# A change to a kernel

A Trainium2 kernel in raw Bass. Each change is traced through the code before it is run; then its result is given, and at the end why.

## The inputs

From the reference program:

~~~python
kernel_name = 'mk_gnn_ffn_d4_gnn_r32_3b1894'
~~~

The reference program's inputs, by name, type and shape:

~~~text
x: float32 [256, 768]
src: int32 [8192]
dst: int32 [8192]
edge_type_34: int32 [8192]
L0_gnn_W1: float32 [768, 6144]
L0_gnn_a_src1: float32 [8, 768]
L0_gnn_a_dst1: float32 [8, 768]
L0_gnn_b1: float32 [6144]
L0_gnn_W2: float32 [6144, 768]
L0_gnn_a_src2: float32 [1, 768]
L0_gnn_a_dst2: float32 [1, 768]
L0_gnn_b2: float32 [768]
L0_ffn_fc1_w: float32 [96, 768]
L0_ffn_fc1_b: float32 [96]
L0_ffn_fc2_w: float32 [768, 96]
L0_ffn_fc2_b: float32 [768]
L0_ffn_gate_pair: float32 [6, 2, 768]
L0_ffn_atom_in_w: float32 [5, 96, 768]
L0_ffn_atom_in_b: float32 [5, 96]
L0_ffn_atom_out_w: float32 [5, 768, 96]
L0_ffn_atom_out_b: float32 [5, 768]
L0_ffn_balance_bias: float32 [6, 2]
L1_gnn_W1: float32 [768, 6144]
L1_gnn_a_src1: float32 [8, 768]
L1_gnn_a_dst1: float32 [8, 768]
L1_gnn_b1: float32 [6144]
L1_gnn_W2: float32 [6144, 768]
L1_gnn_a_src2: float32 [1, 768]
L1_gnn_a_dst2: float32 [1, 768]
L1_gnn_b2: float32 [768]
L1_ffn_W1: float32 [512, 768]
L1_ffn_b1: float32 [512]
L1_ffn_W2: float32 [768, 512]
L1_ffn_b2: float32 [768]
L1_ffn_Wo: float32 [768, 768]
L1_ffn_bo: float32 [768]
L1_ffn_gamma: float32 [768]
L1_ffn_beta: float32 [768]
L2_gnn_W: float32 [768, 768]
L2_gnn_b: float32 [768]
L2_ffn_router_w: float32 [768, 8]
L2_ffn_router_b: float32 [8]
L2_ffn_w1: float32 [8, 768, 64]
L2_ffn_w2: float32 [8, 768, 64]
L2_ffn_w3: float32 [8, 64, 768]
L3_gnn_W_rel: float32 [34, 768, 768]
L3_gnn_W_root: float32 [768, 768]
L3_gnn_b_rgcn: float32 [768]
L3_gnn_W_gcn: float32 [768, 768]
L3_gnn_b_gcn: float32 [768]
L3_ffn_Wr: float32 [768, 8]
L3_ffn_br: float32 [8]
L3_ffn_W1: float32 [8, 768, 96]
L3_ffn_b1: float32 [8, 96]
L3_ffn_W2: float32 [8, 96, 768]
L3_ffn_b2: float32 [8, 768]
L3_ffn_ln_g: float32 [768]
L3_ffn_ln_b: float32 [768]
~~~

## The kernel

This version passes the check below. Parts that the changes do not touch are left out, as marked.

~~~python
from contextlib import ExitStack, contextmanager
import numpy as np
import concourse.bass as bass
from concourse import mybir
FP32 = mybir.dt.float32
BF16 = mybir.dt.bfloat16
FP32R = mybir.dt.float32r
INT32 = mybir.dt.int32
UINT32 = mybir.dt.uint32
ALU = mybir.AluOpType
ACT = mybir.ActivationFunctionType
AX = mybir.AxisListType
P = 128
N = 256
M = N // P
D = 768
K = D // P
E = 8192
ET = E // P
G = 4
HEADS = 8
REL = 34
HALF = D // 2
NONE = -1.0e30
LN_EPS = 1e-5
DUMP = REL * N
ROWS = DUMP + 2 * N
NCLS, ATOMS, FH = 6, 5, 96
INNER = 512
# ... lines 30 to 32 left out
    def __init__(self, eng, sem):
        self.eng, self.sem, self.base, self.n = eng, sem, 0, 0
    def __call__(self, ins):
        ins.then_inc(self.sem, 1)
        self.n += 1
        self.eng.wait_ge(self.sem, self.base + self.n)
    @contextmanager
    def loop(self, first, last, each):
        before = self.n
        with self.eng.Fori(first, last) as i:
            self.base, self.n = (i - first) * each + before, 0
            yield i
            assert self.n == each, self.n
        self.base, self.n = 0, before + (last - first) * each
def gnn_ffn_kernel(nc, t):
    ctx = ExitStack()
    with ctx:
        def sb(name, shape, dt=FP32):
            return ctx.enter_context(nc.sbuf_tensor(name, shape, dt))
        def sem(name):
            return ctx.enter_context(nc.semaphore(name))
# ... lines 54 to 59 left out
        h_hi = sb("h_hi", [P, M, D], FP32R)
# ... lines 61 to 64 left out
        h_sb = z_b[:, :, :].rearrange("p (m a) n -> p m (a n)", m=M)
# ... lines 66 to 89 left out
        osrc = sb("osrc", [P, G, N], BF16)
        kdiag = sb("kdiag", [P, G, P])
        same = sb("same", [P, G, P], BF16)
# ... lines 93 to 96 left out
        rows = sb("rows", [P, G, N])
# ... lines 98 to 129 left out
        def batches(buf):
            return buf[:, 0:G * N].bitcast(BF16).rearrange("p (a g n) -> p a g n", a=2, g=G)
        all_src, all_dst = batches(spare), batches(a_bc[:, :, :].rearrange("p a n -> p (a n)"))
        hrow = prob[0:FH + 1, 0, :]
        bank = [ctx.enter_context(nc.psum_tensor(f"bank{i}", [P, 512], FP32)) for i in range(8)]
        table = nc.dram_tensor("table", (ROWS, N), FP32, kind="Internal").ap()
# ... lines 136 to 139 left out
        ld_x, ld_edge, ld_const = sem("ld_x"), sem("ld_edge"), sem("ld_const")
# ... lines 141 to 146 left out
        e_hot, e_used, e_cnt, e_mask = sem("e_hot"), sem("e_used"), sem("e_cnt"), sem("e_mask")
        b_hot, b_key, b_same, b_tri, b_first, b_rows, b_kept = [sem("b_" + s) for s in ("hot", "key", "same", "tri", "first", "rows", "kept")]
# ... lines 149 to 153 left out
        h_mm, h_kept, h_high, h_low = sem("h_mm"), sem("h_kept"), sem("h_high"), sem("h_low")
# ... lines 155 to 167 left out
        C_GAT, C_FFN0, C_FFN1, C_GCN2, C_FFN2, C_ROOT, C_REL, C_GCN3, C_FFN3 = (0, 20), 18, 38, 41, 42, 45, 46, 80, 81
        def nth(c):
            return c - 1 if c < C_GAT[1] else c - 3
        NTH_GAT = (0, 18)
        SHAPES = {C_FFN0: (P, (3, 3), (ATOMS + 1) * FH), C_FFN0 + 1: (FH + 1, (3, 3), D), C_FFN1: (P, (3, 3), INNER),
                  C_FFN1 + 1: (P, (3, 1), D), C_FFN2: (P, (3, 3), INNER), C_FFN2 + 1: (P, (3, 3), INNER),
                  C_FFN2 + 2: (P, (3, 1), D), C_FFN3 + 1: (HID3 + 1, (3, 3), D), C_FFN3 + 2: (HID3 + 1, (1, 1), D)}
        WHOLE = (P, (3, 3), D)
        def used(c):
            return c + 3
        NCONST = 7
        LD_MID = {1: 16 * 3, 2: 16 * 6, 3: 16 * 11}
        def row_tiles(dram, n):
            return dram.rearrange("(k p) n -> p k n", p=n)
        def flat(ap):
            return ap.rearrange("p a b -> p (a b)")
        NODE_BANKS = [[(3, 0, 512, 0), (5, 0, 256, 512)], [(6, 0, 512, 0), (7, 0, 256, 512)]]
        SUM_BANKS = [[(0, 0, 512, 0), (2, 0, 256, 512)], [(1, 0, 512, 0), (2, 256, 512, 512)]]
        HT3 = [[flat(ap[0:HID3 + 1, 2 * j:2 * j + 2, :]) for ap in (hid_hi, hid_lo)] for j in range(3)] + \
              [[ap[0:HID3 + 1, 0, 0:512] for ap in (h_hi, h_lo)]]
        ZT = [flat(ap[0:FH + 1, 2:6, :])[:, 0:ATOMS * P] for ap in (hid_hi, hid_lo)]
        REL_A = [alpha, prob]
        REL_T = [(hid_hi, hid_lo), (xT_hi, xT_lo)]
        block = ctx.enter_context(nc.Block())
        @block.sync
        def _(sp):
            sp.dma_start(x_sb[:, :, :], row_tiles(t["x"], P)).then_inc(ld_x, 16)
            for j, name in enumerate(("src", "dst", "edge_type_34")):
                sp.dma_start(edge_i[:, j, :], t[name]).then_inc(ld_edge, 16)
            def load(n, dram, shape=WHOLE):
                rows_, tiles, cols = shape
                for p in range(2):
                    sp.wait_ge(w_high[p], n)
                    sp.wait_ge(w_low[p], n)
                    sp.dma_start(w_in[0:rows_, p, 0:tiles[p], 0:cols],
                                 row_tiles(dram, rows_)[:, p * tiles[0]:p * tiles[0] + tiles[p], :]).then_inc(w_full[p], 16)
            def load_chunk(c, dram):
                load(nth(c), dram, SHAPES.get(c, WHOLE))
            def gat(layer):
                w1, w2, n0 = t[f"L{layer}_gnn_W1"], t[f"L{layer}_gnn_W2"], NTH_GAT[layer]
                load(n0 + 1, w1[:, 0:D])
                if layer == 0:
                    sp.wait_ge(zeroed, 1)
                    sp.dma_start(table.rearrange("(p t) n -> p t n", p=P),
                                 zrow[:, :].unsqueeze(1).to_broadcast([P, ROWS // P, N])).then_inc(cleared, 16)
                with sp.Fori(0, HEADS - 1) as h:
                    load(h * 2 + (n0 + 2), w1[:, bass.ds((h + 1) * D, D)])
                    load(h * 2 + (n0 + 3), w2[bass.ds(h * D, D), :])
                load(n0 + 2 * HEADS, w2[(HEADS - 1) * D:HEADS * D, :])
# ... lines 217 to 239 left out
        def _(pool):
# ... lines 241 to 255 left out
            pool.iota(iota[:, :], pattern=[[1, N]], base=0, channel_multiplier=0,
                      allow_small_or_imprecise_dtypes=True).then_inc(consts, 1)
            pool.iota(pcol[:, :], pattern=[[0, 1]], base=DUMP, channel_multiplier=1,
                      allow_small_or_imprecise_dtypes=True).then_inc(consts, 1)
            pool.iota(iota8[:, :], pattern=[[1, 8]], base=-8, channel_multiplier=0,
                      allow_small_or_imprecise_dtypes=True).then_inc(consts, 1)
            def low(n, half, shape=WHOLE):
                rows_, tiles, cols = shape
                pool.wait_ge(w_high[1], n + 1)
                pool.tensor_tensor(w_lo[0:rows_, half, 3:3 + tiles[1], 0:cols], w_in[0:rows_, 1, 0:tiles[1], 0:cols],
                                   w_hi[0:rows_, half, 3:3 + tiles[1], 0:cols].bitcast(FP32), ALU.subtract).then_inc(w_low[1], 1)
            def low_chunk(c):
                low(nth(c), c % 2, SHAPES.get(c, WHOLE))
            def index(b):
                pool.wait_ge(e_added, b * (16 * G) + 16)
                pool.wait_ge(b_first, b + 1)
                step(pool.tensor_tensor(row_f[:, :], spill[:, bass.ds(b * G, G)], first[:, :], ALU.mult))
                step(pool.tensor_tensor(row_f[:, :], row_f[:, :], key[:, bass.ds(b * G, G)], ALU.add))
                pool.sem_inc(b_turn, 1)
                step(pool.tensor_copy(row_i[:, :], row_f[:, :]))
                pool.sem_inc(b_taken, 1)
            def add(b, g):
                pool.wait_ge(b_kept, b * 2 + (g // 2 + 1))
                pool.wait_ge(e_added, b * (16 * G) + (16 * g + 16))
                pool.sem_inc(b_turn, 1)
                pool.indirect_dma_start(
                    out=table, out_offset=bass.IndirectOffsetOnAxis(ap=row_i[:, g:g + 1], axis=0),
                    in_=rows[:, g, :], in_offset=None, compute_op=ALU.add).then_inc(e_added, 16)
            def batch(b):
                index(b)
                for g in range(G):
                    add(b, g)
            def gat(layer):
                n0, b0 = NTH_GAT[layer], layer * HEADS
                def head(h):
                    low(h * 2 + (n0 + 2), 0)
                    batch(h + (b0 - 1))
                    low(h * 2 + (n0 + 3), 1)
                for half in range(2):
                    low(n0 + 2 + half, half)
                with step.loop(1, HEADS - 1, 3) as h:
                    head(h)
                low(n0 + 2 * HEADS, 1)
                batch(HEADS - 2 + b0)
                batch(HEADS - 1 + b0)
# ... lines 301 to 304 left out
            pool.indirect_dma_start(
                out=table, out_offset=bass.IndirectOffsetOnAxis(ap=dump_i[:, :], axis=0),
                in_=zrow[:, :], in_offset=None, compute_op=ALU.add).then_inc(e_added, 16)
            gat(0)
            low_chunk(C_FFN0)
# ... lines 310 to 320 left out
        def _(pe):
            def mm(out, lhsT, rhs, start=True, stop=True, **kw):
                return pe.matmul(out, lhsT, rhs, start=start, stop=stop, **kw)
            def mm3(outs, lhsT, start, stop, **kw):
                for a in range(2):
                    for out, rhs in outs:
                        for b in range(2 - a):
                            last = mm(out, lhsT[a], rhs[b], start and a + b == 0, stop and a == 1, **kw)
                return last
            def part(hi, lo, *idx):
                return hi[idx], lo[idx]
            def weights(n):
                for p in range(2):
                    pe.wait_ge(w_low[p], n + 1)
            def chunk(c):
                weights(nth(c))
            def seed(banks):
                for b in banks:
                    last = mm(bank[b][:, :], zero[:, 0:P], zero[:, :], True, False, skip_group_check=True)
                return last
            def transposed(i):
                for m in range(M):
                    pe.wait_ge(ln_xn, 2 * i + m + 1)
                    for j in range(3):
                        for k in (2 * j, 2 * j + 1):
                            last = pe.transpose(bank[3 + j][:, (k % 2) * N + m * P:(k % 2) * N + (m + 1) * P],
                                                xn[:, m, k * P:(k + 1) * P], ident[:, :])
                        if m == M - 1:
                            last.then_inc(ln_t, 1)
                pe.wait_ge(ln_low, 3 * i + 3)
            def nodes(m, banks, lhs, rhs):
                n = len(lhs)
                for k in range(n):
                    last = mm3([(bank[b][:, c0:c1], rhs(k, o, o + c1 - c0)) for (b, c0, c1, o) in banks[m]],
                               lhs[k], k == 0, k == n - 1)
                return last
            def add(m, lhs, rhs, end=False):
                n = len(lhs)
                for k in range(n):
                    last = mm3([(bank[b][:, c0:c1], rhs(k, o, o + c1 - c0)) for (b, c0, c1, o) in SUM_BANKS[m]],
                               lhs[k], False, end and k == n - 1, skip_group_check=True)
                return last
            def node_tile(hi, lo, m, ks):
                return [(hi[:, k, m * P:(m + 1) * P], lo[:, k, m * P:(m + 1) * P]) for k in range(ks)]
            def of_w(half, rows_=P):
                return lambda k, c0, c1: (w_hi[0:rows_, half, k, c0:c1], w_lo[0:rows_, half, k, c0:c1])
            def of_h(sm, c0, c1):
                return h_hi[:, sm, c0:c1], h_lo[:, sm, c0:c1]
            def batch_keys(b):
                pe.wait_ge(b_hot, b + 1)
                for g in range(G):
                    last = mm(bank[7][:, g * P:(g + 1) * P], ones[:, :], kdiag[:, g, :])
                last.then_inc(b_key, 1)
            def batch_rows(b, j):
                pe.wait_ge(b_same, b + 1)
                if j == 1:
                    pe.wait_ge(b_kept, b * 2 + 1)
                for g in range(2):
                    last = mm(bank[7][:, g * N:(g + 1) * N], same[:, 2 * j + g, :], osrc[:, 2 * j + g, :])
                last.then_inc(b_rows, 1)
            def spread(u):
                pe.wait_ge(scored, u + 1)
                for m in range(M):
                    last = mm(bank[7][:, m * P:(m + 1) * P], scal[:, m:m + 1].to_broadcast([P, P]), ident[:, :])
                last.then_inc(src_row, 1)
            def turn(u):
                pe.wait_ge(normed, u + 1)
                for sm in range(M):
                    for m in range(M):
                        last = pe.transpose(bank[7][:, sm * N + m * P:sm * N + (m + 1) * P], alpha[:, m, sm * P:(sm + 1) * P], ident[:, :])
                last.then_inc(aT_mm, 1)
            def parts_kept(u):
                pe.wait_ge(aT_low, u + 1)
                pe.wait_ge(h_low, u + 1)
            def gat(layer):
                c0, n0, b0 = C_GAT[layer], NTH_GAT[layer], layer * HEADS
                def up(h, n, first=False):
                    weights(n)
                    for m, banks in ((0, (5, 6)), (1, (3, 4))):
                        if not first:
                            pe.wait_ge(z_kept, (h + HEADS * layer) * 3 + (-2 if m == 0 else 0))
                        if m == 1 and not first:
                            batch_rows(h + (b0 - 1), 0)
                        for k in range(K):
                            if m == 1 and k == K // 2 and not first:
                                batch_rows(h + (b0 - 1), 1)
                            last = mm3([(bank[banks[j]][:, 0:HALF], part(w_hi, w_lo, slice(0, P), 0, k, slice(j * HALF, (j + 1) * HALF)))
                                        for j in range(2)],
                                       part(xT_hi, xT_lo, slice(0, P), k, slice(m * P, (m + 1) * P)), k == 0, k == K - 1)
                        last.then_inc(*((h_mm, 1) if m == 0 else (w_used, 2 if first else 1)))
                def down(h, n, i0, i1, last_head=False):
                    for i in range(i0, i1):
                        m, k = i // K, i % K
                        if m == 0 and k % 2 == 0:
                            pe.wait_ge(hid_low, (h + HEADS * layer) * 3 + (k // 2 + 1))
                        if m == 0 and k % 3 == 0:
                            pe.wait_ge(w_low[k // 3], n + 1)
                        last = mm3([(bank[b][:, c0_:c1], of_w(1)(k, o, o + c1 - c0_)) for (b, c0_, c1, o) in SUM_BANKS[m]],
                                   part(hid_hi, hid_lo, slice(0, P), k, slice(m * P, (m + 1) * P)), False,
                                   last_head and k == K - 1, skip_group_check=True)
                    if i1 == M * K:
                        last.then_inc(w_used, 2 if last_head else 1)
                def attend(h):
                    for j, b in enumerate((5, 3, 4)):
                        for k in (2 * j, 2 * j + 1):
                            for sm in range(M):
                                last = mm3([(bank[b][:, (k % 2) * N:(k % 2 + 1) * N], part(aT_hi, aT_lo, slice(0, P), sm))],
                                           of_h(sm, k * P, (k + 1) * P), sm == 0, sm == M - 1)
                        last.then_inc(att_mm, 1)
                up(0, n0 + 1, True)
                if layer == 0:
                    pe.wait_ge(e_mask, 1)
                seed((0, 1, 2))
                spread(9 * layer)
                turn(9 * layer)
                parts_kept(9 * layer)
                attend(0)
                with pe.Fori(1, HEADS) as h:
                    batch_keys(h + (b0 - 1))
                    up(h, h * 2 + n0)
                    down(h - 1, h * 2 + (n0 + 1), 0, 3)
                    pe.wait_ge(b_kept, h * 2 + 2 * b0)
                    spread(h + 9 * layer)
                    down(h - 1, h * 2 + (n0 + 1), 3, 11)
                    turn(h + 9 * layer)
                    down(h - 1, h * 2 + (n0 + 1), 11, M * K)
                    parts_kept(h + 9 * layer)
                    attend(h)
                batch_keys(HEADS - 1 + b0)
                down(HEADS - 1, n0 + 2 * HEADS, 0, K, True)
                batch_rows(HEADS - 1 + b0, 0)
                down(HEADS - 1, n0 + 2 * HEADS, K, K + K // 2, True)
                batch_rows(HEADS - 1 + b0, 1)
                down(HEADS - 1, n0 + 2 * HEADS, K + K // 2, M * K, True)
                pe.wait_ge(b_kept, 2 * HEADS + 2 * b0)
                spread(HEADS + 9 * layer)
                turn(HEADS + 9 * layer)
                parts_kept(HEADS + 9 * layer)
                for m in range(M):
                    nodes(m, NODE_BANKS, [part(aT_hi, aT_lo, slice(0, P), sm, slice(m * P, (m + 1) * P)) for sm in range(M)],
                          of_h).then_inc(att2_mm, 1)
            pe.wait_ge(consts, NCONST)
            seed((0,)).then_inc(e_used, 2)
            transposed(0)
            with pe.Fori(0, ET // (2 * G)) as i:
                for half in range(2):
                    pe.wait_ge(e_hot, i * 2 + (half + 1))
                    for g in range(G):
                        for m in range(M):
                            last = mm(bank[0][:, m * N:(m + 1) * N], all_dst[:, half, g, m * P:(m + 1) * P], all_src[:, half, g, :],
                                      False, False, skip_group_check=True)
                    last.then_inc(e_used, 1)
            mm(bank[0][:, :], zero[:, 0:P], zero[:, :], False, True, skip_group_check=True).then_inc(e_cnt, 1)
            gat(0)
            transposed(1)
# ... lines 476 to 484 left out
            pe.wait_ge(f_dve[0], 3)
            mm(bank[5][0:FH + 1, 0:2 * NCLS], ones[0:NCLS, 0:FH + 1], flat(wdiag[:, :, :])).then_inc(f_mm[0], 1)
            pe.wait_ge(f_dve[0], 7)
            chunk(C_FFN0 + 1)
# ... lines 489 to 495 left out
            def columns(count, half, hi, lo, ks, first_bank, marks):
                for c in range(count):
                    for k in range(ks):
                        last = mm3([(bank[first_bank + c // 2][:, (c % 2) * N:(c % 2 + 1) * N], part(hi, lo, slice(0, P), k))],
                                   of_w(half)(k, c * P, (c + 1) * P), k == 0, k == ks - 1)
                    if c % 2:
                        last.then_inc(marks[c // 2], 1)
# ... lines 503 to 515 left out
            def gcn(s, half, c):
                chunk(c)
                nodes(0, NODE_BANKS, node_tile(xT_hi, xT_lo, 0, K), of_w(half)).then_inc(g_mm, 1)
                nodes(1, NODE_BANKS, node_tile(xT_hi, xT_lo, 1, K), of_w(half)).then_inc(w_used, 1)
                pe.wait_ge(e_cntT_low, 1)
                pe.wait_ge(g_low, 2 * s + 2)
                for m in range(M):
                    nodes(m, NODE_BANKS, [part(cntT_hi, cntT_lo, slice(0, P), sm, slice(m * P, (m + 1) * P)) for sm in range(M)],
                          of_h).then_inc(g_out, 1)
            def router(s):
                pe.wait_ge(rw_low, s - 1)
                for m in range(M):
                    for k in range(K):
                        last = mm3([(bank[6][:, m * 8:(m + 1) * 8], part(rw_hi, rw_lo, slice(0, P), slice(k * 8, (k + 1) * 8)))],
                                   part(xT_hi, xT_lo, slice(0, P), k, slice(m * P, (m + 1) * P)), k == 0, k == K - 1)
                last.then_inc(f_mm[s], 1)
# ... lines 532 to 558 left out
            def turn_rel(r, half):
                pe.wait_ge(r_norm, r + 1)
                for sm in range(M):
                    for m in range(M):
                        last = pe.transpose(bank[7][:, sm * N + m * P:sm * N + (m + 1) * P], REL_A[half][:, m, sm * P:(sm + 1) * P], ident[:, :])
                last.then_inc(r_t, 1)
            def mean(r):
                pe.wait_ge(r_tlow, r + 1)
                for j in range(3):
                    for k in (2 * j, 2 * j + 1):
                        for sm in range(M):
                            last = mm3([(bank[3 + j][:, (k % 2) * N:(k % 2 + 1) * N], part(aT_hi, aT_lo, slice(0, P), sm))],
                                       of_h(sm, k * P, (k + 1) * P), sm == 0, sm == M - 1)
                    last.then_inc(r_mm, 1)
            def relation(r, half, ahead=True, end=False):
                if ahead:
                    turn_rel(r + 1, 1 - half)
                pe.wait_ge(r_low, r * 3 + 3)
                weights(r + nth(C_REL))
                add(0, node_tile(*REL_T[half], 0, K), of_w(half), end)
                if ahead:
                    mean(r + 1)
                add(1, node_tile(*REL_T[half], 1, K), of_w(half), end).then_inc(w_used, 1)
# ... lines 582 to 612 left out
        def _(act):
            act.dma_start(bias_bc[:, :], t["L0_gnn_b2"].partition_broadcast(P)).then_inc(ld_bias, 16)
            act.dma_start(b1c[:, 0, :], t["L0_gnn_b1"]).then_inc(ld_const, 16)
            act.dma_start(b1c[:, 1, :], t["L1_gnn_b1"]).then_inc(ld_const, 16)
            act.dma_start(bb[:, :], t["L0_ffn_balance_bias"]).then_inc(ld_const, 16)
            act.dma_start(sbias[0:FH, 0:ATOMS + 1], t["ffn0_bias"]).then_inc(ld_const, 16)
            act.dma_start(sbias[:, 6:10], t["L1_ffn_b1"]).then_inc(ld_const, 16)
            act.dma_start(sbias[:, 10:16], t["L1_ffn_b2"]).then_inc(ld_const, 16)
            def row_bc(out, dram, mark):
                act.dma_start(out, dram.partition_broadcast(P)).then_inc(mark, 16)
            def load_heads(layer, h):
                for j, a in enumerate(("a_src1", "a_dst1")):
                    row_bc(a_bc[:, j, :], t[f"L{layer}_gnn_{a}"][bass.ds(h, 1), :].rearrange("a n -> (a n)"), ld_a)
            def load_last(layer):
                for j, a in enumerate(("a_src2", "a_dst2")):
                    row_bc(a_bc[:, j, :], t[f"L{layer}_gnn_{a}"][0, :], ld_a)
            def keep(out, ps, mark, func=ACT.Copy, **kw):
                act.activation(out, ps, func, **kw).then_inc(mark, 1)
            def high(n, free, half, shape=WHOLE):
                rows_, tiles, cols = shape
                act.wait_ge(w_used, free)
                for p in range(2):
                    act.wait_ge(w_full[p], n * 16)
                    keep(w_hi[0:rows_, half, 3 * p:3 * p + tiles[p], 0:cols], w_in[0:rows_, p, 0:tiles[p], 0:cols], w_high[p])
            def high_chunk(c):
                high(nth(c), used(c - 2), c % 2, SHAPES.get(c, WHOLE))
            deviations = [0]
            def deviation(*tiles):
                for m in tiles:
                    deviations[0] += 1
                    act.wait_ge(ln_var, deviations[0])
                    keep(std[:, m:m + 1], mv[:, m, 1:2], ln_std, ACT.Sqrt, bias=LN_EPS)
            def transposed(i):
                for j in range(3):
                    act.wait_ge(ln_t, 3 * i + j + 1)
                    keep(flat(xT_hi[:, 2 * j:2 * j + 2, :]), bank[3 + j][:, :], ln_high)
            def attend(u, ahead):
                act.wait_ge(masked, u + 1)
                for m in range(M):
                    keep(prob[:, m, :], score[:, m, :], exped, ACT.Exp, bias=small[:, m:m + 1])
                ahead()
                act.wait_ge(aT_mm, u + 1)
                keep(flat(aT_hi[:, :, :]), bank[7][:, :], aT_high)
            def gat(layer, after):
                c0, n0, b0 = C_GAT[layer], NTH_GAT[layer], layer * HEADS
                def batch_rows(b, j):
                    if j == 0:
                        act.wait_ge(e_added, b * (16 * G) + 16)
                    act.wait_ge(b_rows, b * 2 + (j + 1))
                    keep(flat(rows[:, 2 * j:2 * j + 2, :]), bank[7][:, :], b_kept)
                def head(h, ahead, first_head=False, last_head=False):
                    u = h + 9 * layer
                    for m, banks in ((0, (5, 6)), (1, (3, 4))):
                        if m == 0:
                            act.wait_ge(h_mm, h + (HEADS * layer + 1))
                        else:
                            act.wait_ge(w_used, h * 2 + used(c0))
                        for out, mark in ((h_sb, h_kept), (h_hi, h_high)):
                            for j in range(2):
                                keep(out[:, m, j * HALF:(j + 1) * HALF], bank[banks[j]][:, 0:HALF], mark)
                        if m == 0 and not first_head:
                            for j in range(2):
                                batch_rows(h + (b0 - 1), j)
                    if not last_head:
                        high(h * 2 + (n0 + 2), h * 2 + (c0 + 3), 0)
                    attend(u, ahead)
                    n2 = n0 + 2 * HEADS if last_head else h * 2 + (n0 + 3)
                    if last_head:
                        high(n2, h * 2 + (c0 + 4), 1)
                    a = (h + HEADS * layer) * 3
                    for j, b in enumerate((5, 3, 4)):
                        act.wait_ge(att_mm, a + (j + 1))
                        for k in (2 * j, 2 * j + 1):
                            last = act.activation(z_b[:, k, :], bank[b][:, (k % 2) * N:(k % 2 + 1) * N], ACT.Identity,
                                                  bias=b1_head[:, k:k + 1])
                        last.then_inc(z_kept, 1)
                    for j in range(3):
                        act.wait_ge(z_neg, a + (j + 1))
                        keep(neg_b[:, 2 * j:2 * j + 2, :], neg_b[:, 2 * j:2 * j + 2, :], z_exp, ACT.Exp)
                    if not last_head:
                        high(n2, h * 2 + (c0 + 4), 1)
                    for j in range(3):
                        act.wait_ge(elu, a + (j + 1))
                        keep(hid_hi[:, 2 * j:2 * j + 2, :], neg_b[:, 2 * j:2 * j + 2, :], hid_high)
                head(0, lambda: load_heads(layer, 1), first_head=True)
                with act.Fori(1, HEADS - 1) as h:
                    head(h, lambda: load_heads(layer, h + 1))
                head(HEADS - 1, lambda: load_last(layer), last_head=True)
                for j in range(2):
                    batch_rows(HEADS - 1 + b0, j)
                act.wait_ge(w_used, used(c0 + 17))
                for m in range(M):
                    for out, mark in ((h_sb, h_kept), (h_hi, h_high)):
                        for (b, c0_, c1, o) in SUM_BANKS[m]:
                            keep(out[:, m, o:o + c1 - c0_], bank[b][:, c0_:c1], mark)
                high_chunk(c0 + 18)
                attend(HEADS + 9 * layer, after)
                high_chunk(c0 + 19)
            deviation(0, 1)
            transposed(0)
            high(1, 1, 0)
            act.wait_ge(ld_const, 16 * 6)
            act.wait_ge(e_cnt, 1)
            load_heads(0, 0)
            gat(0, lambda: load_heads(1, 0))
            act.dma_start(gp[:, :, :], t["L0_ffn_gate_pair"]).then_inc(ld_gate, 16)
            deviation(0, 1)
            transposed(1)
            row_bc(bias_bc[:, :], t["L1_gnn_b2"], ld_bias)
            act.wait_ge(f_dve[0], 1)
            keep(gate[:, 8:11], gate[:, 0:3], f_act[0], ACT.Sqrt)
            act.wait_ge(f_dve[0], 2)
            keep(gate[:, 24:26], gate[:, 22:24], f_act[0], ACT.Exp)
# ... lines 726 to 745 left out
            for c in range(INNER // P):
                act.wait_ge(*((f_mm[1], 1) if c < 2 else (w_used, used(C_FFN1))))
                for out in (z_b, hid_hi):
                    keep(out[:, c, :], bank[3 + c // 2][:, (c % 2) * N:(c % 2 + 1) * N], f_act[1], ACT.Relu,
# ... lines 750 to 755 left out
            for c in range(K):
                act.wait_ge(*((f_mm[1], 2 + c // 2) if c < 4 else (w_used, used(C_FFN1 + 1))))
                for out in (neg_b, xT_hi):
                    keep(out[:, c, :], bank[5 + c // 2][:, (c % 2) * N:(c % 2 + 1) * N], f_act[1], ACT.Identity,
# ... lines 760 to 763 left out
            def gcn(s, c):
                act.wait_ge(e_dinv, 1)
                for m in range(M):
                    act.wait_ge(*((g_mm, s + 1) if m == 0 else (w_used, used(c))))
                    for out, mark in ((h_sb, g_kept), (h_hi, g_high)):
                        for (b, c0, c1, o) in NODE_BANKS[m]:
                            keep(out[:, m, o:o + c1 - c0], bank[b][:, c0:c1], mark, scale=dinv[:, m:m + 1])
# ... lines 771 to 791 left out
            for m in range(M):
                act.wait_ge(*((f_mm[2], 4) if m == 0 else (w_used, used(C_FFN2 + 2))))
                for (b, c0, c1, o) in NODE_BANKS[m]:
                    keep(outb[:, m, o:o + c1 - c0], bank[b][:, c0:c1], f_act[2])
# ... lines 796 to 799 left out
            def load_counts(r, half):
                act.dma_start(ct[:, half, :, :], table[bass.ds(r * N, N), :].rearrange("(m p) n -> p m n", p=P))\
                   .then_inc(ld_ct[half], 16)
# ... lines 803 to 837 left out
        def _(dve):
            step = Steps(dve, dve_step)
            add_, mul, mx = ALU.add, ALU.mult, ALU.max
            def tt(out, a, b, op):
                return dve.tensor_tensor(out, a, b, op)
            def ts(out, a, s1, op0, s2=None, op1=None):
                return dve.tensor_scalar(out, a, s1, s2, op0, op1) if op1 is not None else dve.tensor_scalar(out, a, s1, None, op0)
            def dot(out, a, b, acc, op0=mul, op1=add_):
                return dve.tensor_tensor_reduce(out=out, in0=a, in1=b, scale=1.0, scalar=0.0, op0=op0, op1=op1, accum_out=acc)
            def low_of(out, whole, high_, mark):
                tt(out, whole, high_.bitcast(FP32), ALU.subtract).then_inc(mark, 1)
            def low(n, half, shape=WHOLE):
                rows_, tiles, cols = shape
                dve.wait_ge(w_high[0], n + 1)
                low_of(w_lo[0:rows_, half, 0:tiles[0], 0:cols], w_in[0:rows_, 0, 0:tiles[0], 0:cols],
                       w_hi[0:rows_, half, 0:tiles[0], 0:cols], w_low[0])
            def low_chunk(c):
                low(nth(c), c % 2, SHAPES.get(c, WHOLE))
            moments_taken = [0]
            def moments(buf, m):
                for j in range(2):
                    last = dve.bn_stats(stats[:, m, j, :], buf[:, m, j * HALF:(j + 1) * HALF])
                step(last)
                dve.bn_aggr(mv[:, m, :], flat(stats[:, m, :, :])).then_inc(ln_var, 1)
                moments_taken[0] += 1
                dve.wait_ge(ln_std, moments_taken[0])
                step(dve.reciprocal(rstd[:, m:m + 1], std[:, m:m + 1]))
            def normalise(m):
                moments(x_sb, m)
                ts(xn[:, m, :], x_sb[:, m, :], mv[:, m, 0:1], ALU.subtract, rstd[:, m:m + 1], mul).then_inc(ln_xn, 1)
            def transposed(i):
                for j in range(3):
                    dve.wait_ge(ln_high, 3 * i + j + 1)
                    low_of(flat(xT_lo[:, 2 * j:2 * j + 2, :]), bank[3 + j][:, :], flat(xT_hi[:, 2 * j:2 * j + 2, :]), ln_low)
            def turned(i, bias=None):
                dve.wait_ge(ln_xn, 2 * i + 2)
                transposed(i)
                if bias is not None:
                    dve.wait_ge(ld_bias, 16 * (bias + 1))
                    for m in range(M):
                        last = tt(x_sb[:, m, :], x_sb[:, m, :], bias_bc[:, :], add_)
                    step(last)
            def scores(u, layer, ahead):
                dve.wait_ge(ld_a, u * 32 + 32)
                for j, m in ((0, 0), (1, 0), (0, 1), (1, 1)):
                    dve.wait_ge(h_kept, u * 4 + (2 * m + 2))
                    last = dot(junk[:, :], h_sb[:, m, :], a_bc[:, j, :], scal[:, 2 * j + m:2 * j + m + 1])
                    if (j, m) == (0, 1):
                        last.then_inc(scored, 1)
                        dve.wait_ge(scored, u + 1)
                    else:
                        step(last)
                dve.wait_ge(h_high, u * 4 + 4)
                low_of(h_lo[:, :, :], h_sb[:, :, :], h_hi[:, :, :], h_low)
                dve.wait_ge(src_row, u + 1)
                for m in range(M):
                    last = ts(score[:, m, :], bank[7][:, 0:N], scal[:, 2 + m:3 + m], add_)
                step(last)
                step(dve.scalar_tensor_tensor(flat(leaky[:, :, :]), flat(score[:, :, :]), 0.2, flat(score[:, :, :]), mul, mx))
                step(tt(flat(score[:, :, :]), flat(leaky[:, :, :]), flat(mask[:, :, :]), add_))
                dve.tensor_reduce(small[:, 0:M], score[:, :, :], AX.X, mx, negate=True).then_inc(masked, 1)
                ahead()
                for m in range(M):
                    dve.wait_ge(exped, u * 2 + m + 1)
                    last = dot(leaky[:, m, :], prob[:, m, :], cnt[:, layer, m, :], small[:, 2 + m:3 + m])
                step(last)
                if layer == 1:
                    step(ts(small[:, 2:4], small[:, 2:4], 1e-16, add_))
                step(dve.reciprocal(small[:, 4:6], small[:, 2:4]))
                for m in range(M):
                    last = ts(alpha[:, m, :], leaky[:, m, :], small[:, 4 + m:5 + m], mul)
                last.then_inc(normed, 1)
                dve.wait_ge(aT_high, u + 1)
                low_of(flat(aT_lo[:, :, :]), bank[7][:, :], flat(aT_hi[:, :, :]), aT_low)
            def batch_firsts(b):
                dve.wait_ge(b_key, b + 1)
                for g in range(G):
                    last = dve.tensor_scalar(same[:, g, :], bank[7][:, g * P:(g + 1) * P], key[:, bass.ds(b * G + g, 1)], None, ALU.is_equal)
                last.then_inc(b_same, 1)
                dve.wait_ge(b_same, b + 1)
                tt(kdiag[:, :, :], same[:, :, :], tril[:, :].unsqueeze(1).to_broadcast([P, G, P]), mul).then_inc(b_tri, 1)
                dve.wait_ge(b_tri, b + 1)
                dve.wait_ge(b_taken, b + 1)
                dve.tensor_reduce(first[:, :], kdiag[:, :, :], AX.X, mx).then_inc(b_first, 1)
            def gat(layer):
                c0, n0 = C_GAT[layer], NTH_GAT[layer]
                step(ts(flat(mask[:, :, :]), flat(cnt[:, layer, :, :]), 0.0, ALU.is_equal, NONE, mul))
                def head(h, first_head=False, last_head=False):
                    b = h + HEADS * layer
                    step(dve.tensor_copy(b1_head[:, :], b1c[:, layer, bass.ds(h * K, K)]))
                    scores(h + 9 * layer, layer, lambda: None if first_head or last_head else low(h * 2 + (n0 + 2), 0))
                    if first_head:
                        low(n0 + 2, 0)
                    for g in range(G):
                        dve.tensor_scalar(osrc[:, g, :], iota[:, :], edge_f[:, 0, bass.ds(b * G + g, 1)], None, ALU.is_equal)
                        last = dve.tensor_scalar(kdiag[:, g, :], ident[:, :], key[:, bass.ds(b * G + g, 1)], None, mul)
                    last.then_inc(b_hot, 1)
                    if last_head:
                        low(n0 + 2 * HEADS, 1)
                    a = (h + HEADS * layer) * 3
                    for j in range(3):
                        dve.wait_ge(z_kept, a + (j + 1))
                        ts(flat(neg_b[:, 2 * j:2 * j + 2, :]), flat(z_b[:, 2 * j:2 * j + 2, :]), 0.0, ALU.min).then_inc(z_neg, 1)
                    for j in range(3):
                        dve.wait_ge(z_exp, a + (j + 1))
                        dve.scalar_tensor_tensor(flat(neg_b[:, 2 * j:2 * j + 2, :]), flat(neg_b[:, 2 * j:2 * j + 2, :]), -1.0,
                                                 flat(z_b[:, 2 * j:2 * j + 2, :]), add_, mx).then_inc(elu, 1)
                    if not last_head:
                        batch_firsts(b)
                    for j in range(3):
                        dve.wait_ge(hid_high, a + (j + 1))
                        low_of(hid_lo[:, 2 * j:2 * j + 2, :], neg_b[:, 2 * j:2 * j + 2, :], hid_hi[:, 2 * j:2 * j + 2, :], hid_low)
                    if last_head:
                        batch_firsts(b)
                    else:
                        low(h * 2 + (n0 + 3), 1)
                head(0, first_head=True)
                with step.loop(1, HEADS - 1, 9 + layer) as h:
                    head(h)
                head(HEADS - 1, last_head=True)
                scores(HEADS + 9 * layer, layer, lambda: low_chunk(c0 + 18))
                low_chunk(c0 + 19)
                for m in range(M):
                    dve.wait_ge(att2_mm, 2 * layer + m + 1)
                    step(to_stream(m))
                    normalise(m)
            def to_stream(m):
                for (b, c0, c1, o) in NODE_BANKS[m]:
                    last = tt(x_sb[:, m, o:o + c1 - c0], x_sb[:, m, o:o + c1 - c0], bank[b][:, c0:c1], add_)
                return last
            dve.wait_ge(consts, NCONST)
            dve.wait_ge(ld_x, 16)
            for m in range(M):
                normalise(m)
            turned(0, bias=0)
            dve.wait_ge(ld_const, 16 * 6)
            dve.wait_ge(ld_edge, 48)
            step(dve.tensor_copy(edge_f[:, :, :], edge_i[:, :, :]))
            step(dve.scalar_tensor_tensor(key[:, :], edge_f[:, 2, :], float(N), edge_f[:, 1, :], mul, add_))
            step(ts(spill[:, :], key[:, :], -1.0, mul, pcol[:, 0:1], add_))
            with dve.Fori(0, ET // (2 * G)) as i:
                for half in range(2):
                    dve.wait_ge(e_used, i * 2 + (half + 1))
                    for g in range(G):
                        for j, out in ((0, all_src), (1, all_dst)):
                            last = dve.tensor_scalar(out[:, half, g, :], iota[:, :], edge_f[:, j, bass.ds(i * (2 * G) + (half * G + g), 1)],
                                                     None, ALU.is_equal)
                    last.then_inc(e_hot, 1)
            low(1, 0)
            dve.wait_ge(e_cnt, 1)
            for j in range(2):
                last = dve.tensor_copy(flat(cnt[:, j, :, :]), bank[0][:, :])
            step(last)
            for m in range(M):
                last = tt(cnt[:, 0, m, m * P:(m + 1) * P], cnt[:, 0, m, m * P:(m + 1) * P], ident[:, :], add_)
            last.then_inc(e_mask, 1)
            dve.wait_ge(e_mask, 1)
            gat(0)
            turned(1)
            cls = xn[0:NCLS, 0, :]
            dve.wait_ge(ld_const, 16 * 6)
            dve.wait_ge(ld_gate, 16)
            step(dot(junk[0:NCLS, :], cls, cls, gate[:, 0:1]))
            for r in range(2):
                step(dot(junk[0:NCLS, :], gp[:, r, :], gp[:, r, :], gate[:, 1 + r:2 + r]))
                last = dot(junk[0:NCLS, :], cls, gp[:, r, :], gate[:, 3 + r:4 + r])
                if r == 0:
                    step(last)
            last.then_inc(f_dve[0], 1)
            dve.wait_ge(f_act[0], 1)
            step(ts(gate[:, 12:15], gate[:, 8:11], 1e-12, mx))
            step(dve.reciprocal(gate[:, 16:19], gate[:, 12:15]))
            step(ts(gate[:, 20:22], gate[:, 3:5], gate[:, 16:17], mul))
# ... lines 1011 to 1048 left out
            def plus_beta():
                for m in range(M):
                    last = tt(x_sb[:, m, :], x_sb[:, m, :], beta_bc[:, :], add_)
                step(last)
            def affine_out(m, bias):
                for (b, c0, c1, o) in NODE_BANKS[m]:
                    if bias:
                        last = tt(h_sb[:, m, o:o + c1 - c0], bank[b][:, c0:c1], hbias_bc[:, o:o + c1 - c0], add_)
                    else:
                        last = dve.tensor_copy(h_sb[:, m, o:o + c1 - c0], bank[b][:, c0:c1])
                step(last)
                moments(h_sb, m)
                step(dve.scalar_tensor_tensor(h_sb[:, m, :], h_sb[:, m, :], mv[:, m, 0:1], gamma_bc[:, :], ALU.subtract, mul))
                return dve.scalar_tensor_tensor(x_sb[:, m, :], h_sb[:, m, :], rstd[:, m:m + 1], x_sb[:, m, :], mul, add_)
# ... lines 1063 to 1078 left out
            for m in range(M):
                dve.wait_ge(*((f_mm[1], 4) if m == 0 else (w_used, used(C_FFN1 + 2))))
                step(affine_out(m, True))
                normalise(m)
            def gcn_low(s):
                for m in range(M):
                    dve.wait_ge(g_kept, 4 * s + 2 * m + 2)
                    dve.wait_ge(g_high, 4 * s + 2 * m + 2)
                    low_of(h_lo[:, m, :], h_sb[:, m, :], h_hi[:, m, :], g_low)
                dve.wait_ge(rw_high, s + 1)
                low_of(rw_lo[:, :], rw[:, :], rw_hi[:, :], rw_low)
            def gcn_out(s):
                for m in range(M):
                    dve.wait_ge(g_out, 2 * s + m + 1)
                    for (b, c0, c1, o) in NODE_BANKS[m]:
                        xs = x_sb[:, m, o:o + c1 - c0]
                        last = dve.scalar_tensor_tensor(xs, bank[b][:, c0:c1], dinv[:, m:m + 1], xs, mul, add_)
                    step(last)
                    normalise(m)
# ... lines 1098 to 1103 left out
            def bc(ap):
                return ap.to_broadcast([P, M, 8])
            i8 = iota8[:, :].unsqueeze(1).to_broadcast([P, M, 8])
            def first_max(p, o):
                step(dve.tensor_reduce(lg[:, o, :, 0], lg[:, p, :, :], AX.X, mx))
                step(tt(lg[:, o + 1, :, :], lg[:, p, :, :], bc(lg[:, o, :, 0:1]), ALU.is_equal))
                step(tt(lg[:, o + 1, :, :], lg[:, o + 1, :, :], i8, mul))
                step(dve.tensor_reduce(lg[:, o + 2, :, 0], lg[:, o + 1, :, :], AX.X, ALU.min))
                step(tt(lg[:, o + 3, :, :], i8, bc(lg[:, o + 2, :, 0:1]), ALU.is_equal))
            def route(s):
                dve.wait_ge(f_mm[s], 1)
                step(tt(lg[:, 0, :, :], bank[6][:, 0:M * 8].rearrange("p (m e) -> p m e", m=M),
                        rb[:, :].unsqueeze(1).to_broadcast([P, M, 8]), add_))
                step(dve.tensor_reduce(lg[:, 15, :, 0], lg[:, 0, :, :], AX.X, mx))
                tt(lg[:, 1, :, :], lg[:, 0, :, :], bc(lg[:, 15, :, 0:1]), ALU.subtract).then_inc(f_dve[s], 1)
                dve.wait_ge(f_act[s], 1)
                step(dve.tensor_reduce(lg[:, 15, :, 1], lg[:, 2, :, :], AX.X, add_))
                step(dve.reciprocal(lg[:, 15, :, 2], lg[:, 15, :, 1]))
                step(tt(lg[:, 3, :, :], lg[:, 2, :, :], bc(lg[:, 15, :, 2:3]), mul))
# ... lines 1123 to 1146 left out
            def shares(half, landed):
                dve.wait_ge(ld_ct[half], landed)
                step(dve.tensor_reduce(small[:, 0:M], ct[:, half, :, :], AX.X, add_))
                step(ts(small[:, 2:4], small[:, 0:M], 1.0, mx))
                step(dve.reciprocal(small[:, 4:6], small[:, 2:4]))
                for m in range(M):
                    last = ts(REL_A[half][:, m, :], ct[:, half, m, :], small[:, 4 + m:5 + m], mul)
                last.then_inc(r_norm, 1)
# ... lines 1155 to 1188 left out
            for m in range(M):
                dve.wait_ge(*((f_mm[3], 2) if m == 0 else (w_used, used(C_FFN3))))
                for (b, c0, c1, o) in NODE_BANKS[m]:
                    last = tt(h_sb[:, m, o:o + c1 - c0], bank[b][:, c0:c1], hbias_bc[:, o:o + c1 - c0], add_)
# ... lines 1193 to 1208 left out
def kernel(**inputs):
# ... lines 1210 to 1213 left out
    def put(name, v):
        arrays[name] = np.ascontiguousarray(v)
# ... lines 1216 to 1244 left out
    for name, v in arrays.items():
        t[name] = nc.dram_tensor(name, v.shape, mybir.dt.from_np(v.dtype), kind="ExternalInput").ap()
    t["out"] = nc.dram_tensor("out", (N, D), FP32, kind="ExternalOutput").ap()
# ... lines 1248 to 1251 left out
~~~

## The check

Each version is built for the chip and then run in the instruction-level simulator with its race detector on. The run must end, and the outputs must be finite and agree with the reference within bounds. A version can fail by a data race, a semaphore race, a deadlock, NaN or inf, wrong values, a read of memory that it has not written, or a refusal by the build. The simulator fills memory that was never written with NaN and refuses most reads of bytes that still belong to an earlier tile.

## Change 1, to the kernel above

~~~diff
--- before.py
+++ after.py
@@ -371,12 +371,12 @@
                 for g in range(G):
                     last = mm(bank[7][:, g * P:(g + 1) * P], ones[:, :], kdiag[:, g, :])
                 last.then_inc(b_key, 1)
-            def batch_rows(b, j):
+            def batch_rows(b, j, to=7):
                 pe.wait_ge(b_same, b + 1)
-                if j == 1:
+                if j == 1 and to == 7:
                     pe.wait_ge(b_kept, b * 2 + 1)
                 for g in range(2):
-                    last = mm(bank[7][:, g * N:(g + 1) * N], same[:, 2 * j + g, :], osrc[:, 2 * j + g, :])
+                    last = mm(bank[to][:, g * N:(g + 1) * N], same[:, 2 * j + g, :], osrc[:, 2 * j + g, :])
                 last.then_inc(b_rows, 1)
             def spread(u):
                 pe.wait_ge(scored, u + 1)
@@ -428,8 +428,7 @@
                                            of_h(sm, k * P, (k + 1) * P), sm == 0, sm == M - 1)
                         last.then_inc(att_mm, 1)
                 up(0, n0 + 1, True)
-                if layer == 0:
-                    pe.wait_ge(e_mask, 1)
+                pe.wait_ge(*((e_mask, 1) if layer == 0 else (b_kept, 2 * b0)))
                 seed((0, 1, 2))
                 spread(9 * layer)
                 turn(9 * layer)
@@ -447,13 +446,12 @@
                     parts_kept(h + 9 * layer)
                     attend(h)
                 batch_keys(HEADS - 1 + b0)
-                down(HEADS - 1, n0 + 2 * HEADS, 0, K, True)
-                batch_rows(HEADS - 1 + b0, 0)
-                down(HEADS - 1, n0 + 2 * HEADS, K, K + K // 2, True)
-                batch_rows(HEADS - 1 + b0, 1)
-                down(HEADS - 1, n0 + 2 * HEADS, K + K // 2, M * K, True)
-                pe.wait_ge(b_kept, 2 * HEADS + 2 * b0)
+                down(HEADS - 1, n0 + 2 * HEADS, 0, M * K, True)
+                pe.wait_ge(b_same, HEADS + b0)
                 spread(HEADS + 9 * layer)
+                pe.wait_ge(h_high, (HEADS + 9 * layer) * 4 + 4)
+                for j in range(2):
+                    batch_rows(HEADS - 1 + b0, j, to=j)
                 turn(HEADS + 9 * layer)
                 parts_kept(HEADS + 9 * layer)
                 for m in range(M):
@@ -655,11 +653,11 @@
                 keep(flat(aT_hi[:, :, :]), bank[7][:, :], aT_high)
             def gat(layer, after):
                 c0, n0, b0 = C_GAT[layer], NTH_GAT[layer], layer * HEADS
-                def batch_rows(b, j):
+                def batch_rows(b, j, at=7):
                     if j == 0:
                         act.wait_ge(e_added, b * (16 * G) + 16)
                     act.wait_ge(b_rows, b * 2 + (j + 1))
-                    keep(flat(rows[:, 2 * j:2 * j + 2, :]), bank[7][:, :], b_kept)
+                    keep(flat(rows[:, 2 * j:2 * j + 2, :]), bank[at][:, :], b_kept)
                 def head(h, ahead, first_head=False, last_head=False):
                     u = h + 9 * layer
                     for m, banks in ((0, (5, 6)), (1, (3, 4))):
@@ -698,15 +696,15 @@
                 with act.Fori(1, HEADS - 1) as h:
                     head(h, lambda: load_heads(layer, h + 1))
                 head(HEADS - 1, lambda: load_last(layer), last_head=True)
-                for j in range(2):
-                    batch_rows(HEADS - 1 + b0, j)
+                high(nth(c0 + 18), c0 + 17, 0, SHAPES.get(c0 + 18, WHOLE))
                 act.wait_ge(w_used, used(c0 + 17))
-                for m in range(M):
-                    for out, mark in ((h_sb, h_kept), (h_hi, h_high)):
+                for out, mark in ((h_sb, h_kept), (h_hi, h_high)):
+                    for m in range(M):
                         for (b, c0_, c1, o) in SUM_BANKS[m]:
                             keep(out[:, m, o:o + c1 - c0_], bank[b][:, c0_:c1], mark)
-                high_chunk(c0 + 18)
                 attend(HEADS + 9 * layer, after)
+                for j in range(2):
+                    batch_rows(HEADS - 1 + b0, j, at=j)
                 high_chunk(c0 + 19)
             deviation(0, 1)
             transposed(0)
@@ -955,7 +953,8 @@
                 with step.loop(1, HEADS - 1, 9 + layer) as h:
                     head(h)
                 head(HEADS - 1, last_head=True)
-                scores(HEADS + 9 * layer, layer, lambda: low_chunk(c0 + 18))
+                low_chunk(c0 + 18)
+                scores(HEADS + 9 * layer, layer, lambda: None)
                 low_chunk(c0 + 19)
                 for m in range(M):
                     dve.wait_ge(att2_mm, 2 * layer + m + 1)
@@ -970,7 +969,6 @@
             for m in range(M):
                 normalise(m)
             turned(0, bias=0)
-            dve.wait_ge(ld_const, 16 * 6)
             dve.wait_ge(ld_edge, 48)
             step(dve.tensor_copy(edge_f[:, :, :], edge_i[:, :, :]))
             step(dve.scalar_tensor_tensor(key[:, :], edge_f[:, 2, :], float(N), edge_f[:, 1, :], mul, add_))
@@ -992,6 +990,7 @@
                 last = tt(cnt[:, 0, m, m * P:(m + 1) * P], cnt[:, 0, m, m * P:(m + 1) * P], ident[:, :], add_)
             last.then_inc(e_mask, 1)
             dve.wait_ge(e_mask, 1)
+            dve.wait_ge(ld_const, 16 * 6)
             gat(0)
             turned(1)
             cls = xn[0:NCLS, 0, :]
~~~

### Trace

1. Hunks in order.
 - PE `batch_rows` gains `to`; with `to != 7` the `b_kept` wait for j=1 is skipped.
 - PE `gat` start: layer 1 now waits `b_kept >= 2*b0` before `seed((0, 1, 2))`.
 - PE `gat` end: `down` is one call of 12 steps; then a `b_same` wait, `spread`, an `h_high` wait, `batch_rows` into banks 0 and 1, `turn`.
 - ACT `batch_rows` gains `at`. At the end of `gat`, `high` for chunk c0+18 comes first with threshold c0+17, the `h_sb`/`h_hi` loops are swapped, and the last batch's rows are copied after `attend`.
 - DVE: `low_chunk(c0 + 18)` moves before `scores`.
 - DVE: the `ld_const` wait moves from after `turned(0)` to before `gat(0)`.

2. Threshold c0+17: does `w_used >= 17` prove half 0 free? Used counts: `up(0)` adds 2, each `up(h)` and `down(h-1)` adds 1, and the last `down` adds 2. The layer total is 2+7+7+2 = 18. The passing wait `used(c0 + 17)` = 20 must be reached by the last `down`, so the layer starts at 2; the line that gives this start is left out. Then `up(0)` gives 4, `up(1)` 5, `down(0)` 6, `up(2)` 7, so `up(h)` gives 2h+3 and `up(7)` gives 17. The passing line `high(h * 2 + (n0 + 2), h * 2 + (c0 + 3), 0)` follows that formula. For layer 1 the start is 22 after the two FFN0 chunks, and `up(7)` gives 37 = c0+17. On PE, half 0 is read in `gat` by `up` only (`w_hi, w_lo, slice(0, P), 0`), while `down` uses `of_w(1)`. The new threshold is exact.

3. Does that early `high` ever get its data? `nth(18)` = 17, so it waits `w_full >= 272`. SP `load(17)` needs `w_high` and `w_low` at 17. `w_high` comes from ACT's `high(16)` in the last head. DVE does `low(n0 + 2 * HEADS, 1)` in its last head, and Pool does its `low(16, 1)` before `batch(6)`. Pool reaches it after `batch(5)`, whose rows ACT copied in head 6. No dependence on u=8 is printed. The SP lines that issue this load are left out. Layer 1 gives `nth(38)` = 35 after `n0 + 16` = 34, and 38 % 2 = 0 agrees with half 0.

4. DVE `low_chunk(c0 + 18)` before `scores`: it waits `w_high[0] >= 18`, which step 3's `high` gives. ACT is past its last-head `elu` waits by then, and DVE issued those earlier. It writes `w_lo` half 0 only after `w_high`, hence after `up(7)` stopped reading it. No cycle arises.

5. Bank 7 at `spread(8)`. Its last contents are batch 7's keys, from `batch_keys(HEADS - 1 + b0)`. Readers are the DVE `is_equal` instructions, and `last.then_inc(b_same, 1)` marks them. The added wait is 8 in layer 0 and 16 in layer 1, exactly b+1 for b=7 and 15. Older ACT reads of bank 7 (rows of batch 6, `aT_hi` of head 7) were closed by `b_kept >= 14` and `parts_kept(7)` inside the loop. Batch 7's rows no longer use bank 7, so dropping the `b_kept` wait leaves no reader uncovered.

6. Banks 0 and 1 as targets: can PE overwrite sums that ACT still reads? `h_high` grows 4 per unit. For u=8 the wait is 8*4+4 = 36, the last of the four new `h_hi` copies; for u=17 it is 72. With the loops swapped, all `h_sb` copies precede all `h_hi` copies, and the Trainium skill's PSUM page calls the ScalarE queue strict FIFO. So count 36 implies that bank 0, 1 and 2 reads are over. Closed by `pe.wait_ge(h_high, ...)`.

7. Do the swapped loops break DVE's `h_kept` counts? `scores` waits u*4+2 for m=0 and u*4+4 for m=1. `h_sb` marks arrive as two for m=0, then two for m=1, giving 34 and 36. Correct. The write of `h_sb` over `z_b` still follows ACT's `elu` waits, and the write of `h_hi` still follows `w_used >= 20`, after `attend(7)` on PE.

8. `batch_rows` into j: operands are BF16 `same` and `osrc` into FP32 banks, two starts at columns 0 and 256. The second `first_mm` clears bits only, and neither half accumulates afterwards, so the data survive. The accumulation in those banks ended with the `last_head` stop. The j=0 and j=1 outputs are in separate banks, so skipping the `b_kept` wait is harmless: ACT may read bank 0 while PE writes bank 1.

9. Lifetime of `same`, `osrc`, `rows`. DVE rewrites `osrc` in layer 1, after `aT_high` of u=8; that follows `turn(8)`, which PE issues after both `batch_rows`, and matmuls complete in order. `rows` is written after `e_added >= 7*64+16` = 464, when batch 6's adds have landed. Pool's `add(7, g)` waits `b_kept` 15 and 16, supplied in the order j=0, 1. The increment counts of `b_rows` and `b_kept` are unchanged.

10. Can the later `b_kept` lock anything? ACT reaches it after `attend(8)`, which needs `masked` and `aT_mm`. `masked` needs `src_row`, and that needs `scored`; PE then needs `h_high`, already given before `attend`. `turn` needs `normed`, which needs `exped`. The chain is acyclic. Afterwards ACT needs `e_added` 464 from Pool's batch 6, whose rows were copied in head 7. Pool then runs batch 7 and `low(17)`, SP issues `load(18)`, and `high_chunk(c0 + 19)` follows. ACT gave `b_kept` 16 before that wait. DVE's `low_chunk(c0 + 19)` waits behind it without holding back anything listed.

11. Reuse of banks 0 and 1 before ACT copies them out? Layer 1's `seed` waits `b_kept >= 16`. Even earlier PE work, `transposed(1)`, needs `ln_xn`, which needs `ln_std` from ACT's `deviation(0, 1)`, queued after these copies. After layer 1 the FFN1 lines are partly left out, but `chunk` waits for `w_low`. On Pool that lies behind batch 15's adds and so behind `b_kept` 32. The reads precede any reuse.

12. Moved `ld_const` wait: between the old and new places DVE reads `edge_i` (`ld_edge`), `pcol`, `iota` and `ident` (`consts`), bank 0 (`e_cnt`) and weights (`w_high`). `b1c`, loaded under `ld_const`, is first read in `gat` by `b1_head`, after the new wait. 96 is all six loads.

13. Weighing: no count failed. The riskiest access is the PE write of banks 0 and 1 over the finished sums; the `h_high` wait at 36 and 72 closes it. What remains is in unprinted lines, chiefly the SP loads after `gat`. The forecast is a pass.

Verdict before the run: it passes the check (chance of passing: 88 in 100).

### Result

The version passed the check.

## Why change 1 passed

A near version failed with a data race:

~~~text
PsumBankConflict: PSUM bank conflict (core 0): PE WRITE(bank0) and the earlier Activation READ(bank0) both use PSUM bank 0, partitions 0-31, and nothing orders them: the earlier instruction is Activation instruction #267 and engine PE is only synchronized with Activation instructions through #266.
Prior Instruction I-3638 : ACT Activation out=[dt.float32r@h_hi_set:[[1536, 128], [1, 512]]] in=[dt.float32@bank0_set:[[512, 128], [1, 512]], 0, 1, 0] func=ActivationFunctionType.Copy  update:S[h_high]++1
[cut]
~~~

From that version to this one:

~~~diff
--- before.py
+++ after.py
@@ -450,4 +450,5 @@
                 pe.wait_ge(b_same, HEADS + b0)
                 spread(HEADS + 9 * layer)
+                pe.wait_ge(h_high, (HEADS + 9 * layer) * 4 + 4)
                 for j in range(2):
                     batch_rows(HEADS - 1 + b0, j, to=j)
~~~

The easiest place to break is the reuse of banks 0 and 1. ACT reads the head sums there twice, first into `h_sb` (`h_kept`), then into `h_hi` (`h_high`), while PE now writes the last batch's rows there with `batch_rows(HEADS - 1 + b0, j, to=j)`.

The line that keeps it right is `pe.wait_ge(h_high, (HEADS + 9 * layer) * 4 + 4)`: 36 for u=8 and 72 for u=17, the last of the four `h_hi` copies.

The near version differs only by lacking that line. There PE's last tie to ACT is `scored`, waited for in `spread`. DVE increments it after the dot with j=0, m=1, which waits `h_kept` for u*4+4, the last `h_sb` copy. That fits "only synchronized with Activation instructions through #266". Instruction #267 reads bank 0 into `h_hi` and carries `update:S[h_high]++1`, so it is the first `h_hi` copy. The unit (8 or 17) is not named; u=8 is likely. A similar clash on bank 1 is likely but not run.

The deciding rule comes from the message: a PE write and an ACT read of one bank must be ordered. The skill's PSUM page agrees and calls the collision a hardware error. In the kernel before the change the rows went to bank 7, guarded by `b_kept`.

The trace in hindsight. The forecast was right. Step 6 decided it: it asked whether PE can overwrite sums that ACT still reads and closed this with the `h_high` wait, recounted as 8*4+4 = 36 and 17*4+4 = 72. The near version's conflict is exactly the one that this step closes. Steps 5, 7, 9 and 12 also recount correctly (`b_same` 8 and 16, `h_kept` 34 and 36, `e_added` 7*64+16 = 464, `ld_const` 96).

Steps 2, 3 and 11 leaned on left-out lines: the start value of `w_used`, the SP loads after `gat`, and the FFN1 part. The pass settles these for the checker.

To carry over. When a change writes new results into PSUM banks that another engine copies out more than once, check that what the writer waits on covers the last copy, for example that copy's semaphore, or one that is incremented after a wait for that last copy. An indirect wait, here `scored` after `h_kept`, may cover only the first set of copies.
